# A change to a kernel

A Trainium2 kernel in raw Bass. Each change is traced through the code before it is run; then its result is given, and at the end why.

## The inputs

The reference program's inputs, by name, type and shape:

~~~text
L0_attn_x: float32 [2, 2048, 128]
L0_attn_wq: float32 [128, 128]
L0_attn_bq: float32 [128]
L0_attn_wk: float32 [128, 128]
L0_attn_bk: float32 [128]
L0_attn_wv: float32 [128, 128]
L0_attn_bv: float32 [128]
L0_ffn_router_w: float32 [128, 8]
L0_ffn_router_b: float32 [8]
L0_ffn_expert_w: float32 [8, 128, 128]
L0_ffn_expert_b: float32 [8, 128]
L1_attn_ln1_g: float32 [128]
L1_attn_ln1_b: float32 [128]
L1_attn_ln2_g: float32 [128]
L1_attn_ln2_b: float32 [128]
L1_attn_rms_in_w: float32 [128]
L1_attn_Wq: float32 [128, 128]
L1_attn_Wk: float32 [128, 128]
L1_attn_Wv: float32 [128, 256]
L1_attn_conv_q_w: float32 [128, 4]
L1_attn_conv_k_w: float32 [128, 4]
L1_attn_conv_v_w: float32 [256, 4]
L1_attn_Wa: float32 [128, 4]
L1_attn_dt_bias: float32 [4]
L1_attn_A_log: float32 [4]
L1_attn_Wb: float32 [128, 4]
L1_attn_Wg: float32 [128, 256]
L1_attn_o_norm_w: float32 [64]
L1_attn_Wo: float32 [256, 128]
L1_attn_W2: float32 [128, 128]
L1_attn_b2: float32 [128]
L1_ffn_gate_w: float32 [128, 8]
L1_ffn_gate_b: float32 [8]
L1_ffn_w1: float32 [8, 128, 512]
L1_ffn_b1: float32 [8, 512]
L1_ffn_w2: float32 [8, 512, 128]
L1_ffn_b2: float32 [8, 128]
~~~

## The kernel

This version passes the check below. Parts that the changes do not touch are left out, as marked.

~~~python
import concourse.bass as bass
from concourse import mybir
from contextlib import ExitStack
F32 = mybir.dt.float32
F32R = mybir.dt.float32r
ALU = mybir.AluOpType
ACT = mybir.ActivationFunctionType
AX = mybir.AxisListType
P = 128
B, S, D = 2, 2048, 128
TILES = B * S // P
GT = 4
GROUPS = TILES // GT
GW = GT * P
E = 8
F = 512
FC = F // P
LN_EPS = 1e-5
def wait_alone(eng, passed, sem, value):
    eng.wait_ge(sem, value)
    eng.sem_inc(passed, 1)
class Semaphores:
    def __init__(self, ctx, nc, name):
        self.nc, self.name, self.held, self.stack = nc, name, [], ExitStack()
        ctx.callback(self.clear)
# ... lines 26 to 40 left out
class Chain:
    def __init__(self, eng, sem, passed=None):
        self.eng, self.sem, self.base, self.n, self.outer = eng, sem, 0, 0, []
        self.passed = passed
    def turn(self, i, per):
        self.outer.append((self.base, self.n, per))
        self.base, self.n = self.base + self.n + i * per, 0
    def leave(self, count):
        base, n, per = self.outer.pop()
        assert self.n == per, ("links in a pass", self.n, per)
        self.base, self.n = base, n + count * per
# ... lines 52 to 55 left out
    def link(self, ins):
        self.eng.wait_ge(self.sem, self.mark(ins))
    def link_alone(self, ins):
        wait_alone(self.eng, self.passed, self.sem, self.mark(ins))
class Front:
    def __init__(self, ctx, sem, nc, name, X, ident, neg_half, banks, psum, passed):
        self.passed = passed
        self.nc, self.X, self.ident, self.neg_half = nc, X, ident, neg_half
        self.banks, self.psum = banks, psum
        sb = lambda n, s, dt=F32: ctx.enter_context(nc.sbuf_tensor(f"{name}_{n}", s, dt))
        self.stats = sb("stats", [P, GT, 6])
        self.mv = sb("mean_var", [P, GT, 2])
        self.veps = sb("var_eps", [P, GT])
        self.rstd = sb("rstd", [P, GT])
        self.xn = sb("xn", [P, GT, D])
        self.var_ready = sem("var_ready")
        self.veps_ready = sem("veps_ready")
        self.rstd_ready = sem("rstd_ready")
        self.xn_ready = sem("xn_ready")
        self.xt_ready = sem("xt_ready")
        self.high_ready = sem("high_ready")
        self.low_ready = sem("low_ready")
    def rows(self, g):
        return self.X[:, bass.ts(g, GT), :]
    def vector_stats(self, dve, chain, g):
        nc, x = self.nc, self.rows(g)
        for t in range(GT):
            ins = nc.vector.bn_stats(self.stats[:, t, :], x[:, t, :])
        chain.link_alone(ins)
        for t in range(GT):
            ins = nc.vector.bn_aggr(self.mv[:, t, :], self.stats[:, t, :])
        ins.then_inc(self.var_ready, 1)
    def gpsimd_rstd(self, pool, g):
        nc = self.nc
        wait_alone(pool, self.passed, self.var_ready, g + 1)
        nc.gpsimd.tensor_scalar(self.veps[:], self.mv[:, :, 1], LN_EPS, None, ALU.add)\
            .then_inc(self.veps_ready, 1)
        wait_alone(pool, self.passed, self.veps_ready, g + 1)
        nc.gpsimd.tensor_tensor(self.rstd[:], self.veps[:], self.neg_half[:], ALU.pow)\
            .then_inc(self.rstd_ready, 1)
    def vector_normalize(self, dve, g, first=False):
        nc, x = self.nc, self.rows(g)
        dve.wait_ge(self.rstd_ready, g + 1)
        if not first:
            dve.wait_ge(self.xt_ready, g)
        for t in range(GT):
            ins = nc.vector.tensor_scalar(self.xn[:, t, :], x[:, t, :], self.mv[:, t, 0:1],
                                          self.rstd[:, t:t + 1], ALU.subtract, ALU.mult)
        ins.then_inc(self.xn_ready, 1)
    def tensor_transpose(self, pe, g, par):
        pe.wait_ge(self.xn_ready, g + 1)
        for t in range(GT):
            ins = self.nc.tensor.transpose(self.psum[:, self.banks[par], t * P:(t + 1) * P],
                                           self.xn[:, t, :], self.ident[:])
        ins.then_inc(self.xt_ready, 1)
    def scalar_high(self, act, g, par, high):
        act.wait_ge(self.xt_ready, g + 1)
        self.nc.scalar.activation(high, self.psum[:, self.banks[par], :], ACT.Copy)\
            .then_inc(self.high_ready, 1)
    def vector_low(self, dve, g, par, high, low):
        dve.wait_ge(self.high_ready, g + 1)
        self.nc.vector.tensor_tensor(low, self.psum[:, self.banks[par], :], high.bitcast(F32),
                                     ALU.subtract).then_inc(self.low_ready, 1)
def three_products(pe_nc, out, left, right, start=True, stop=True, skip=False):
    (lh, ll), (rh, rl) = left, right
    for n, (a, b) in enumerate(((lh, rh), (lh, rl), (ll, rh))):
        ins = pe_nc.tensor.matmul(out, a, b, start=(start and n == 0), stop=(stop and n == 2),
                                  skip_group_check=skip)
    return ins
def first_mixture(nc, name, X, ident, neg_half, psum, W, first_wait):
    with ExitStack() as ctx:
        sb = lambda n, s, dt=F32: ctx.enter_context(nc.sbuf_tensor(f"{name}_{n}", s, dt))
        sem = Semaphores(ctx, nc, name)
        fr = Front(ctx, sem, nc, name, X, ident, neg_half, (0, 1), psum, W.passed)
        xh, xl = sb("xh", [P, 2, GW], F32R), sb("xl", [P, 2, GW], F32R)
        lg, ex, eq = sb("logits", [P, GT, E]), sb("exps", [P, GT, E]), sb("eq", [P, GT, E])
# ... lines 132 to 134 left out
        LOGITS, CT, OUT = 2, 3, (4, 6)
        dve_chain = sem("dve_chain")
        logits_ready, shifted_ready, exp_ready = sem("logits_ready"), sem("shifted_ready"), sem("exp_ready")
# ... lines 138 to 176 left out
        with nc.Block() as block:
# ... lines 178 to 229 left out
            def _(pe):
                def route(g, par):
                    pe.wait_ge(fr.low_ready, g + 1)
                    for t in range(GT):
                        tok = slice(t * P, (t + 1) * P)
# ... lines 235 to 237 left out
                def experts(g, par, t, first=False):
                    tok = slice(t * P, (t + 1) * P)
                    if not (first and t < 2):
                        pe.wait_ge(experts_used, g * GT + t - 1)
                    for half in range(2):
                        cols = slice(half * 4 * D, (half + 1) * 4 * D)
# ... lines 244 to 254 left out
                def bias(g):
# ... lines 256 to 280 left out
def attention(nc, name, X, ident, neg_half, psum, W):
    SCALE = float(D) ** -0.5
# ... lines 283 to 285 left out
    with ExitStack() as ctx:
        sb = lambda n, s, dt=F32: ctx.enter_context(nc.sbuf_tensor(f"{name}_{n}", s, dt))
        sem = Semaphores(ctx, nc, name)
        fr = Front(ctx, sem, nc, name, X, ident, neg_half, (0, 1), psum, W.passed)
        xh, xl = sb("xh", [P, GW], F32R), sb("xl", [P, GW], F32R)
# ... lines 291 to 301 left out
        dve_chain = sem("dve_chain")
# ... lines 303 to 308 left out
        with nc.Block() as block:
# ... lines 310 to 365 left out
            def _(pool):
                def stage(i, j, par):
                    cols = bass.ts(j, P)
                    nc.gpsimd.tensor_copy(qsh[:, par, :], qh[:, cols])
                    nc.gpsimd.tensor_copy(qsl[:, par, :], ql[:, cols]).then_inc(staged, 1)
                with pool.Fori(0, B) as b:
                    with pool.Fori(0, GB) as j:
# ... lines 373 to 376 left out
                        nc.gpsimd.tensor_tensor(vl[:, tiles, :], v32[:], vh[:, tiles, :].bitcast(F32),
                                                ALU.subtract).then_inc(vl_ready, 1)
# ... lines 379 to 387 left out
            def _(act):
                def project(g, cols, tiles):
# ... lines 390 to 396 left out
                    nc.scalar.activation(vh[:, tiles, :], v32[:], ACT.Copy).then_inc(vh_ready, 1)
                def exps(i, par, c):
                    act.wait_ge(nbias_ready, i + 1)
                    nc.scalar.activation(prob[:, c * 512:(c + 1) * 512], psum[:, c, :], ACT.Exp,
                                         bias=nbias[:, par:par + 1], scale=SCALE,
                                         accum_out=rsum[:, par, c:c + 1]).then_inc(exp_ready, 1)
                def high(i, c):
                    act.wait_ge(pt_ready, i * NC + c + 1)
                    nc.scalar.activation(ph[:, c % 2, :], psum[:, TB[c % 2], :], ACT.Copy)\
                        .then_inc(ph_ready, 1)
# ... lines 407 to 427 left out
            def _(pe):
                def project(g):
                    fr.tensor_transpose(pe, g, 0)
                    pe.wait_ge(fr.low_ready, g + 1)
                    three_products(nc, psum[:, KB, :], (W.wkh[:], W.wkl[:]), (xh[:], xl[:])).then_inc(k_ready, 1)
                    three_products(nc, psum[:, QB, :], (W.wqh[:], W.wql[:]), (xh[:], xl[:])).then_inc(q_ready, 1)
                    for t in range(GT):
                        tok = slice(t * P, (t + 1) * P)
                        ins = three_products(nc, psum[:, VB, tok], (xh[:, tok], xl[:, tok]), (W.wvh[:], W.wvl[:]))
# ... lines 437 to 440 left out
                def scores(i, par, first=False):
                    pe.wait_ge(staged, i + 1)
                    for c in range(NC):
                        if not first:
                            pe.wait_ge(exp_ready, (i - 1) * NC + c + 1)
                        cols = slice(c * 512, (c + 1) * 512)
                        three_products(nc, psum[:, c, :], (qsh[:, par, :], qsl[:, par, :]),
                                       (kh[:, cols], kl[:, cols])).then_inc(scores_ready, 1)
                def turn(i, c):
                    pe.wait_ge(exp_ready, i * NC + c + 1)
                    for k in range(4):
                        cols = slice((c * 4 + k) * P, (c * 4 + k + 1) * P)
                        ins = nc.tensor.transpose(psum[:, TB[c % 2], k * P:(k + 1) * P], prob[:, cols], ident[:])
                    ins.then_inc(pt_ready, 1)
                def weigh(i, par, c):
                    pe.wait_ge(pl_ready, i * NC + c + 1)
                    for k in range(4):
                        tok = slice(k * P, (k + 1) * P)
                        ins = three_products(nc, psum[:, OB[par], 0:D], (ph[:, c % 2, tok], pl[:, c % 2, tok]),
# ... lines 460 to 463 left out
                def outputs(i, par):
                    turn(i, 0)
                    turn(i, 1)
                    weigh(i, par, 0)
                    turn(i, 2)
                    weigh(i, par, 1)
                    turn(i, 3)
                    weigh(i, par, 2)
                    weigh(i, par, 3)
                with pe.Fori(0, B) as b:
                    with pe.Fori(0, GB) as j:
                        project(b * GB + j)
                    pe.wait_ge(vl_ready, b * GB + GB)
                    scores(b * QT, 0, first=True)
                    with pe.Fori(0, QT // 2 - 1) as j:
                        for par in range(2):
                            scores(b * QT + j * 2 + par + 1, 1 - par)
                            outputs(b * QT + j * 2 + par, par)
# ... lines 482 to 519 stand in the diff
                chain = Chain(dve, dve_chain, W.passed)
                def vector_first(mask):
# ... lines 522 to 537 stand in the diff
                chain.link(nc.vector.tensor_tensor(one[:], lg[:], bc(top[:]), ALU.is_equal))
                vector_first(one)
                chain.link(nc.vector.scalar_tensor_tensor(tmp[:], one[:], -3e38, lg[:], ALU.mult, ALU.add))
                chain.link(nc.vector.tensor_reduce(top[:], tmp[:], AX.X, ALU.max))
                chain.link(nc.vector.tensor_tensor(two[:], tmp[:], bc(top[:]), ALU.is_equal))
                vector_first(two)
                chain.link(nc.vector.tensor_tensor(one[:], one[:], two[:], ALU.add))
                dve.wait_ge(exp_ready, 1)
                chain.link(nc.vector.tensor_tensor(one[:], one[:], ex[:], ALU.mult))
                chain.link(nc.vector.tensor_reduce(tot[:], one[:], AX.X, ALU.add))
                chain.link(nc.vector.reciprocal(top[:], tot[:]))
                nc.vector.scalar_tensor_tensor(coef[:], one[:], 0.5, bc(top[:]), ALU.mult, ALU.mult)\
                    .then_inc(coef_ready, 1)
                for g in range(GROUPS):
                    dve.wait_ge(bias_ready, g + 1)
                    x = fr.rows(g)
                    nc.vector.tensor_tensor(x, psum[:, 4 + g % 4, :].rearrange("p (t d) -> p t d", d=D), x, ALU.add)\
# ... lines 555 to 660 stand in the diff
                                              coef[:, n * TILES // 2:(n + 1) * TILES // 2, :]
                                              .rearrange("p t e -> p (t e)"), ident[:])
                ins.then_inc(ct_ready, 1)
                pe.wait_ge(coefT_ready, 1)
                pe.wait_ge(b2_loaded, TILES // 2 * 16)
                for g in range(GROUPS):
                    if g >= 4:
                        pe.wait_ge(bias_used, g - 3)
                    n, q = g // 4, g % 4
# ... lines 670 to 709 stand in the diff
KEY, VAL = H * KD, H * VD
CONV = 4
RMS_EPS = 1e-6
NQ = TILES * H
def row_stats(nc, eng, chain, stats, mv, src):
    for t in range(GT):
        ins = nc.vector.bn_stats(stats[:, t, :], src[:, t, :])
    chain.link_alone(ins)
    for t in range(GT):
        ins = nc.vector.bn_aggr(mv[:, t, :], stats[:, t, :])
    return ins
def inverse_root(nc, pool, passed, sem, count, out, src, tmp, scale, eps, power):
    nc.gpsimd.tensor_scalar(tmp, src, scale, eps, ALU.mult, ALU.add).then_inc(sem, 1)
    wait_alone(pool, passed, sem, count + 1)
    nc.gpsimd.tensor_tensor(out, tmp, power, ALU.pow).then_inc(sem, 1)
def delta_inputs(nc, X, ident, neg_half, psum, W, M):
    with ExitStack() as ctx:
        sb = lambda n, s, dt=F32: ctx.enter_context(nc.sbuf_tensor(f"in_{n}", s, dt))
        sem = Semaphores(ctx, nc, "in")
        stats, mv = sb("stats", [P, GT, 6]), sb("mv", [P, GT, 2])
# ... lines 730 to 732 left out
        hT = sb("hT", [P, GW])
        cv = sb("cv", [P, 4, GW + CONV - 1])
        acc, th = sb("acc", [P, 4, GW]), sb("th", [P, 4, GW])
        sg = sb("sg", [P, GT, VAL])
        sq2, ss2, rq, rqt = sb("sq2", [P, 2, GW]), sb("ss2", [P, 32]), sb("rq", [P, 32]), sb("rqt", [P, 32])
        fac, nh32 = sb("fac", [P, 32]), sb("nh32", [P, 32])
        dve_chain, pool_chain, act_chain = sem("dve_chain"), sem("pool_chain"), sem("act_chain")
        mv_ready, r1_ready, r2_ready, y_ready, ss_ready, r3_ready, h_ready = (
            sem(n) for n in ("mv_ready", "r1_ready", "r2_ready", "y_ready", "ss_ready", "r3_ready", "h_ready"))
# ... lines 742 to 751 left out
        with nc.Block() as block:
            @block.vector
            def _(dve):
                chain = Chain(dve, dve_chain, W.passed)
                dve.wait_ge(wloaded, 16 * M.n_loads)
                with dve.Fori(0, B) as b:
                    chain.turn(b, 1 + (GROUPS // B) * 15)
                    chain.link_alone(nc.vector.memset(cv[:, :, GW:GW + CONV - 1], 0.0))
                    with dve.Fori(0, GROUPS // B) as j:
                        chain.turn(j, 15)
                        g = b * (GROUPS // B) + j
                        x, rows = X[:, bass.ts(g, GT), :], bass.ts(g, GT)
                        row_stats(nc, dve, chain, stats, mv, x).then_inc(mv_ready, 1)
# ... lines 765 to 771 left out
                        row_stats(nc, dve, chain, stats, mv, h0).then_inc(mv_ready, 1)
# ... lines 773 to 778 left out
                        nc.vector.tensor_tensor(y[:], y[:], tiles4(M.ln1b[:]), ALU.add).then_inc(y_ready, 1)
# ... lines 780 to 782 left out
                        ins.then_inc(h_ready, 1)
                        nc.vector.tensor_copy(cv[:, :, 0:CONV - 1], cv[:, :, GW:GW + CONV - 1]).then_inc(halo_ready, 1)
# ... lines 785 to 793 left out
                        for c in range(4):
                            dve.wait_ge(th_ready, g * 4 + c + 1)
                            nc.vector.scalar_tensor_tensor(th[:, c, :], th[:, c, :], 1.0, acc[:, c, :],
                                                           ALU.add, ALU.mult).then_inc(s2_ready, 1)
# ... lines 798 to 875 left out
            def _(pe):
                with pe.Fori(0, GROUPS) as g:
# ... lines 878 to 893 left out
                    for t in range(GT):
                        tok = slice(t * P, (t + 1) * P)
# ... lines 896 to 905 left out
def delta_decays(nc, psum, M):
    with ExitStack() as ctx:
        sb = lambda n, s, dt=F32: ctx.enter_context(nc.sbuf_tensor(f"dec_{n}", s, dt))
        sem = Semaphores(ctx, nc, "dec")
# ... lines 910 to 913 left out
        dve_chain, act_ready, na_ready, pe_ready, g_ready, tot_ready = (
            sem(n) for n in ("dve_chain", "act_ready", "na_ready", "pe_ready", "g_ready", "tot_ready"))
        flat = lambda t: t[:].rearrange("p t h -> p (t h)")
# ... lines 917 to 962 left out
def delta_scan(nc, ident, psum, M):
    with ExitStack() as ctx:
        sb = lambda n, s, dt=F32: ctx.enter_context(nc.sbuf_tensor(f"sc_{n}", s, dt))
        sem = Semaphores(ctx, nc, "sc")
# ... lines 967 to 973 left out
        T, TT, X = sb("T", [P, U, 32]), sb("TT", [P, U, 32]), sb("X", [P, U, 32])
# ... lines 975 to 980 left out
        dve_chain = sem("dve_chain")
# ... lines 982 to 989 left out
        XB, YB = 0, 1
# ... lines 991 to 1000 left out
        with nc.Block() as block:
# ... lines 1002 to 1119 left out
            def _(pe):
# ... lines 1121 to 1128 left out
                with pe.Fori(0, STEPS) as i:
# ... lines 1130 to 1141 left out
                    for bb in range(B):
                        for h in range(H):
                            rows = slice(32 * h, 32 * h + 32)
# ... lines 1145 to 1156 left out
                    for u in range(U):
                        for n in (0, 2):
                            top, low = slice(32 * n, 32 * n + 32), slice(32 * n + 32, 32 * n + 64)
# ... lines 1160 to 1165 left out
                    for u in range(U):
                        for n in (0, 2):
                            top, low = slice(32 * n, 32 * n + 32), slice(32 * n + 32, 32 * n + 64)
# ... lines 1169 to 1195 left out
                    for bb in range(B):
                        mm(psum[:, 6, bb * VAL:(bb + 1) * VAL], T4[:, bb, 3, :], Sd[:, bb, :], start=(bb == 0), stop=False,
                           skip_group_check=True)
# ... lines 1199 to 1203 left out
                    for bb in range(B):
                        for h in range(H):
                            cols = slice(bb * VAL + h * VD, bb * VAL + (h + 1) * VD)
# ... lines 1207 to 1211 left out
def delta_outputs(nc, X, ident, neg_half, psum, W, M):
    with ExitStack() as ctx:
        sb = lambda n, s, dt=F32: ctx.enter_context(nc.sbuf_tensor(f"out_{n}", s, dt))
        sem = Semaphores(ctx, nc, "out")
        sq, o1 = sb("sq", [P, GT, VAL]), sb("o1", [P, GT, VAL])
        ss, r, rt, nh, half = (sb(n, [P, GT * H]) for n in ("ss", "r", "rt", "nh", "half"))
        oT, hT = sb("oT", [P, 2, GW]), sb("hT", [P, GW])
        x1, y, z = sb("x1", [P, GT, D]), sb("y", [P, GT, D]), sb("z", [P, GT, D])
        stats, mv, r2 = sb("stats", [P, GT, 6]), sb("mv", [P, GT, 2]), sb("r2", [P, GT])
        dve_chain, consts = sem("dve_chain"), sem("consts")
# ... lines 1222 to 1229 left out
        with nc.Block() as block:
            @block.vector
            def _(dve):
# ... lines 1233 to 1235 left out
                with dve.Fori(0, GROUPS) as g:
                    ch.turn(g, LINKS)
                    rows = bass.ts(g, GT)
# ... lines 1239 to 1269 left out
            def _(pool):
                nc.gpsimd.memset(nh[:], -0.5).then_inc(consts, 1)
                nc.gpsimd.memset(half[:], 0.5).then_inc(consts, 1)
                pool.wait_ge(consts, 2)
                with pool.Fori(0, GROUPS) as g:
# ... lines 1275 to 1277 left out
                    nc.gpsimd.tensor_tensor(r[:], rt[:], half[:], ALU.mult).then_inc(r_ready, 1)
# ... lines 1279 to 1281 left out
            def _(act):
                with act.Fori(0, GROUPS) as g:
                    nc.scalar.activation(sq[:], M.v[:, bass.ts(g, GT), :], ACT.Square).then_inc(sq_ready, 1)
                    act.wait_ge(ot_ready, g + 1)
                    nc.scalar.activation(oT[:], psum[:, 0:2, :], ACT.Copy).then_inc(oT_ready, 1)
                    act.wait_ge(ht_ready, g + 1)
                    nc.scalar.activation(hT[:], psum[:, 3, :], ACT.Copy).then_inc(hT_ready, 1)
# ... lines 1289 to 1291 left out
            def _(pe):
                with pe.Fori(0, GROUPS) as g:
# ... lines 1294 to 1304 left out
                    pe.wait_ge(y_ready, g + 1)
# ... lines 1306 to 1313 left out
def gated_delta(nc, X, ident, neg_half, psum, W, A):
    with ExitStack() as ctx:
        sb = lambda n, s, dt=F32: ctx.enter_context(nc.sbuf_tensor(f"gd_{n}", s, dt))
        M = Holder()
        M.passed = W.passed
        M.mean, M.rstd = sb("mean", [P, TILES, 1]), sb("rstd", [P, TILES])
# ... lines 1320 to 1325 left out
        M.wab, M.wo, M.w2 = sb("wab", [P, 2 * H]), sb("wo", [P, 2, D]), sb("w2", [P, D])
# ... lines 1327 to 1330 left out
        M.upto, M.after, M.ones = (consts[:, n * P:(n + 1) * P] for n in range(3))
        M.bmask, M.hmask = consts[:, 384:640], consts[:, 640:644]
        M.eye32, M.level = consts[:, 644:676], consts[:, 676:836].rearrange("p (l k) -> p l k", k=32)
        a = lambda n: A[f"L1_attn_{n}"]
        row = lambda n: a(n).partition_broadcast(P)
        M.loads = [
            (M.wq[:], a("Wq")), (M.wk[:], a("Wk")), (M.wv[:], a("Wv")), (M.wg[:], a("Wg")),
            (M.wab[:, 0:H], a("Wa")), (M.wab[:, H:], a("Wb")), (M.wo[:], a("Wo").rearrange("(n p) d -> p n d", p=P)),
            (M.w2[:], a("W2")), (M.ln1g[:], row("ln1_g")), (M.ln1b[:], row("ln1_b")), (M.ln2g[:], row("ln2_g")),
            (M.ln2b[:], row("ln2_b")), (M.b2[:], row("b2")), (M.rmsw[:], a("rms_in_w").unsqueeze(1)),
            (M.convw[:, 0, :], a("conv_q_w")), (M.convw[:, 1, :], a("conv_k_w")),
            (M.convw[:, 2:4, :], a("conv_v_w").rearrange("(n p) i -> p n i", p=P)), (M.onw[:], row("o_norm_w")),
            (M.dtb[:], row("dt_bias")), (M.alog[:], row("A_log")), (consts[:], A["masks"]),
        ]
        M.n_loads = len(M.loads)
        delta_inputs(nc, X, ident, neg_half, psum, W, M)
        delta_decays(nc, psum, M)
        delta_scan(nc, ident, psum, M)
        delta_outputs(nc, X, ident, neg_half, psum, W, M)
# ... lines 1350 to 1353 left out
    upto, after, ones = r <= c, r > c, np.ones((P, P))
# ... lines 1355 to 1358 left out
    level = [(((r % 32) // n) % 2 == 1) & (c32 // n == (r % 32) // n - 1) for n in (1, 2, 4, 8, 16)]
    return np.concatenate([upto, after, ones, bmask, hmask, eye] + level, axis=1).astype(np.float32)
def build(nc, A, out, phases=(0,1,2,3,4,5)):
    ctx = ExitStack()
    with ctx:
        sb = lambda n, s, dt=F32: ctx.enter_context(nc.sbuf_tensor(n, s, dt))
        sem = lambda n: ctx.enter_context(nc.semaphore(n))
        X = sb("X", [P, TILES, D])
        ident = sb("ident", [P, P])
        neg_half = sb("neg_half", [P, GT])
        psum = ctx.enter_context(nc.psum_tensor("psum", [P, 8, 512], F32))
        W = Holder()
        W.passed = sem("passed")
        rw = sb("rw", [P, E])
        W.ewh, W.ewl = sb("ewh", [P, E * D], F32R), sb("ewl", [P, E * D], F32R)
        W.rwh, W.rwl = sb("rwh", [P, E], F32R), sb("rwl", [P, E], F32R)
# ... lines 1375 to 1380 stand in the diff
        W.wql, W.wkl, W.wvl = (sb(n, [P, D], F32R) for n in ("wql", "wkl", "wvl"))
        W.bq, W.bk, W.bvb = sb("bq", [P, 1]), sb("bk", [P, 1]), sb("bvb", [P, D])
        qkvT_ready, ident_ready = sem("qkvT_ready"), sem("ident_ready")
        x_loaded, w_loaded = sem("x_loaded"), sem("w_loaded")
        consts_ready, ident_zero, ranks = sem("consts_ready"), sem("ident_zero"), sem("ranks")
        w_high, w_low = sem("w_high"), sem("w_low")
        x_dram = A["L0_attn_x"].rearrange("b (t p) d -> p (b t) d", p=P)
        with nc.sbuf_tensor("ew", [P, E * D], F32) as ew, nc.Block() as block:
            @block.sync
            def _(sp):
                sp.dma_start(ew[:].rearrange("p (e d) -> p e d", d=D),
                             A["L0_ffn_expert_w"].rearrange("e h d -> h e d")).then_inc(w_loaded, 16)
                sp.dma_start(rw[:], A["L0_ffn_router_w"]).then_inc(w_loaded, 16)
                sp.dma_start(W.rb[:], A["L0_ffn_router_b"].partition_broadcast(P)).then_inc(w_loaded, 16)
                sp.dma_start(W.eb[:], A["L0_ffn_expert_b"]).then_inc(w_loaded, 16)
                for n, w in enumerate(("wq", "wk", "wv")):
                    sp.dma_start(wraw[:, n, :], A[f"L0_attn_{w}"]).then_inc(w_loaded, 16)
                sp.dma_start(W.bq[:], A["L0_attn_bq"].unsqueeze(1)).then_inc(w_loaded, 16)
                sp.dma_start(W.bk[:], A["L0_attn_bk"].unsqueeze(1)).then_inc(w_loaded, 16)
                sp.dma_start(W.bvb[:], A["L0_attn_bv"].partition_broadcast(P)).then_inc(w_loaded, 16)
                sp.dma_start(gw[:], A["L1_ffn_gate_w"]).then_inc(w_loaded, 16)
                sp.dma_start(W.gb[:], A["L1_ffn_gate_b"].partition_broadcast(P)).then_inc(w_loaded, 16)
                sp.dma_start(b1raw[:], A["L1_ffn_b1"].rearrange("e (c p) -> (e c) p", p=P)).then_inc(w_loaded, 16)
                sp.dma_start(X[:], x_dram).then_inc(x_loaded, 16)
            @block.gpsimd
            def _(pool):
                nc.gpsimd.memset(ident[:], 0.0).then_inc(ident_zero, 1)
                pool.wait_ge(ident_zero, 1)
                nc.gpsimd.affine_select(ident[:], ident[:], [[-1, P]], ALU.not_equal, 1.0, base=0,
                                        channel_multiplier=1).then_inc(consts_ready, 1)
                nc.gpsimd.memset(neg_half[:], -0.5).then_inc(consts_ready, 1)
                for e in range(E):
                    nc.gpsimd.memset(W.rank[:, e:e + 1], float(E - e)).then_inc(consts_ready, 1)
                pool.wait_ge(x_loaded, 16)
            @block.scalar
            def _(act):
                act.wait_ge(w_loaded, 208)
                nc.scalar.activation(W.ewh[:], ew[:], ACT.Copy).then_inc(w_high, 1)
                nc.scalar.activation(W.rwh[:], rw[:], ACT.Copy).then_inc(w_high, 1)
                nc.scalar.activation(W.gwh[:], gw[:], ACT.Copy).then_inc(w_high, 1)
                act.wait_ge(b1T_ready, 1)
                nc.scalar.activation(W.b1T[:], psum[:, 1, 0:E * FC], ACT.Copy)
                act.wait_ge(qkvT_ready, 1)
                for n, h in enumerate((W.wqh, W.wkh, W.wvh)):
                    nc.scalar.activation(h[:], psum[:, 0, n * D:(n + 1) * D], ACT.Copy).then_inc(w_high, 1)
            @block.tensor
            def _(pe):
                pe.wait_ge(w_loaded, 208)
                pe.wait_ge(consts_ready, 1)
                nc.tensor.transpose(psum[:, 1, 0:E * FC], b1raw[:], ident[0:E * FC, 0:E * FC]).then_inc(b1T_ready, 1)
# ... lines 1431 to 1434 left out
            def _(dve):
                dve.wait_ge(w_high, 2)
                nc.vector.tensor_tensor(W.ewl[:], ew[:], W.ewh[:].bitcast(F32), ALU.subtract).then_inc(w_low, 1)
                nc.vector.tensor_tensor(W.rwl[:], rw[:], W.rwh[:].bitcast(F32), ALU.subtract).then_inc(w_low, 1)
                dve.wait_ge(w_high, 3)
                nc.vector.tensor_tensor(W.gwl[:], gw[:], W.gwh[:].bitcast(F32), ALU.subtract).then_inc(w_low, 1)
                dve.wait_ge(w_high, 6)
                for n, (h, l) in enumerate(((W.wqh, W.wql), (W.wkh, W.wkl), (W.wvh, W.wvl))):
                    nc.vector.tensor_tensor(l[:], psum[:, 0, n * D:(n + 1) * D], h[:].bitcast(F32),
                                            ALU.subtract).then_inc(w_low, 1)
# ... lines 1445 to 1457 left out
        with nc.Block() as block:
            @block.sync
            def _(sp):
                sp.dma_start(out.rearrange("b (t p) d -> p (b t) d", p=P), X[:]).then_inc(stored, 16)
                sp.wait_ge(stored, 16)
# ... lines 1463 to 1484 left out
~~~

## The check

Each version is built for the chip and then run in the instruction-level simulator with its race detector on. The run must end, and the outputs must be finite and agree with the reference within bounds. A version can fail by a data race, a semaphore race, a deadlock, NaN or inf, wrong values, a read of memory that it has not written, or a refusal by the build. The simulator fills memory that was never written with NaN and refuses most reads of bytes that still belong to an earlier tile. The race detector takes semaphore waits and drains, with what follows from them, as order. Queue order serves between TensorE's matmuls and transposes, except in the row-tile case below; on another engine it does not order a compute instruction's write after an earlier compute instruction's read, whatever the distance. It also counts as data races, when nothing orders them, two engines on one PSUM bank and 32-partition quadrant, reads included; two matmuls from different row tiles of one tiling mode into one bank and quadrant; and two Pool instructions in which different Q7 cores both read or both write the same 16 partitions, the cores being counted from each operand's start partition. A wait on an engine's compute instruction covers its earlier compute instructions. Most reads of SBUF or PSUM bytes last written under another tensor's name are refused, padding included.

## Change 1, to the kernel above

~~~diff
--- before.py
+++ after.py
@@ -482,38 +482,83 @@
                     scores(b * QT + QT - 1, 1)
                     outputs(b * QT + QT - 2, 0)
                     outputs(b * QT + QT - 1, 1)
+class WholeFront:
+    def __init__(self, ctx, sem, nc, name, X, ident, psum, banks, passed):
+        self.nc, self.X, self.ident, self.psum, self.banks, self.passed = nc, X, ident, psum, banks, passed
+        sb = lambda n, s, dt=F32: ctx.enter_context(nc.sbuf_tensor(f"{name}_{n}", s, dt))
+        self.stats, self.mv = sb("stats", [P, TILES, 6]), sb("mean_var", [P, TILES, 2])
+        self.veps, self.rstd, self.power = sb("var_eps", [P, TILES]), sb("rstd", [P, TILES]), sb("power", [P, TILES])
+        self.xn = sb("xn", [P, 2, GT, D])
+        self.power_ready, self.var_ready, self.veps_ready, self.rstd_ready = (
+            sem("power_ready"), sem("var_ready"), sem("veps_ready"), sem("rstd_ready"))
+        self.xn_ready, self.xt_ready = sem("xn_ready"), sem("xt_ready")
+    def rows(self, g):
+        return self.X[:, bass.ts(g, GT), :]
+    def vector_stats(self, dve, chain):
+        nc = self.nc
+        for t in range(TILES):
+            ins = nc.vector.bn_stats(self.stats[:, t, :], self.X[:, t, :])
+        chain.link(ins)
+        for t in range(TILES):
+            ins = nc.vector.bn_aggr(self.mv[:, t, :], self.stats[:, t, :])
+        ins.then_inc(self.var_ready, 1)
+        dve.wait_ge(self.rstd_ready, 1)
+    def gpsimd_rstd(self, pool):
+        nc = self.nc
+        nc.gpsimd.memset(self.power[:], -0.5).then_inc(self.power_ready, 1)
+        pool.wait_ge(self.power_ready, 1)
+        pool.wait_ge(self.var_ready, 1)
+        nc.gpsimd.tensor_scalar(self.veps[:], self.mv[:, :, 1], LN_EPS, None, ALU.add).then_inc(self.veps_ready, 1)
+        pool.wait_ge(self.veps_ready, 1)
+        nc.gpsimd.tensor_tensor(self.rstd[:], self.veps[:], self.power[:], ALU.pow).then_inc(self.rstd_ready, 1)
+    def vector_normalize(self, dve, g, par, first=False):
+        if not first:
+            dve.wait_ge(self.xt_ready, g - 1)
+        for t in range(GT):
+            tile = bass.ds(g * GT + t, 1)
+            row = lambda ap: ap.rearrange("p o d -> p (o d)")
+            ins = self.nc.vector.tensor_scalar(self.xn[:, par, t, :], row(self.X[:, tile, :]),
+                                               row(self.mv[:, tile, 0:1]), self.rstd[:, tile],
+                                               ALU.subtract, ALU.mult)
+        ins.then_inc(self.xn_ready, 1)
+    def tensor_transpose(self, pe, g, par):
+        pe.wait_ge(self.xn_ready, g + 1)
+        for t in range(GT):
+            ins = self.nc.tensor.transpose(self.psum[:, self.banks[par], t * P:(t + 1) * P],
+                                           self.xn[:, par, t, :], self.ident[:])
+        ins.then_inc(self.xt_ready, 1)
 def second_mixture(nc, name, X, ident, neg_half, psum, W, A):
     with ExitStack() as ctx:
         sb = lambda n, s, dt=F32: ctx.enter_context(nc.sbuf_tensor(f"{name}_{n}", s, dt))
         sem = Semaphores(ctx, nc, name)
-        fr = Front(ctx, sem, nc, name, X, ident, neg_half, (0, 1), psum, W.passed)
-        xh, xl = sb("xh", [P, GW], F32R), sb("xl", [P, GW], F32R)
-        allh, alll = sb("allh", [P, GROUPS, GW], F32R), sb("alll", [P, GROUPS, GW], F32R)
+        HB, YB, CT, LOGITS = (0, 1, 2, 3), (4, 5), 6, 7
+        fr = WholeFront(ctx, sem, nc, name, X, ident, psum, (0, 1), W.passed)
+        xh, xl = sb("xh", [P, GROUPS, GW], F32R), sb("xl", [P, GROUPS, GW], F32R)
+        xT = sb("xT", [P, 2, GW])
         lg, ex = sb("logits", [P, TILES, E]), sb("exps", [P, TILES, E])
         one, two, tmp = sb("one", [P, TILES, E]), sb("two", [P, TILES, E]), sb("tmp", [P, TILES, E])
         top, tot, pick = sb("top", [P, TILES]), sb("total", [P, TILES]), sb("pick", [P, TILES])
         coef = sb("coef", [P, TILES, E])
         coefT = sb("coefT", [P, 2, P])
         b2diag = sb("b2diag", [P, TILES // 2 * D])
-        diag_zero, b2_loaded = sem("diag_zero"), sem("b2_loaded")
-        raw1, raw2 = sb("raw1", [P, 2, F]), sb("raw2", [P, 2, FC, D])
+        w1, w2 = sb("w1", [P, E, F]), sb("w2", [P, E, FC * D])
         w1h, w1l = sb("w1h", [P, 2, F], F32R), sb("w1l", [P, 2, F], F32R)
-        w2h, w2l = sb("w2h", [P, 2, FC, D], F32R), sb("w2l", [P, 2, FC, D], F32R)
-        hh, hl, hf = sb("hh", [P, FC, GW], F32R), sb("hl", [P, FC, GW], F32R), sb("hf", [P, FC, GW])
-        LOGITS, CT, YB = 2, 3, (4, 5)
-        dve_chain = sem("dve_chain")
-        logits_ready, logits_used, copied = sem("logits_ready"), sem("logits_used"), sem("copied")
+        h = sb("h", [P, 2, FC, GW])
+        dve_chain, diag_zero, b2_loaded = sem("dve_chain"), sem("diag_zero"), sem("b2_loaded")
+        w1_loaded, w2_loaded = sem("w1_loaded"), sem("w2_loaded")
+        high_ready, xT_ready, low_ready, logits_ready, logits_used = (
+            sem("high_ready"), sem("xT_ready"), sem("low_ready"), sem("logits_ready"), sem("logits_used"))
         shifted_ready, exp_ready, coef_ready = sem("shifted_ready"), sem("exp_ready"), sem("coef_ready")
         ct_ready, coefT_ready, bias_ready, bias_used = (
             sem("ct_ready"), sem("coefT_ready"), sem("bias_ready"), sem("bias_used"))
-        raw_loaded = [sem("raw_loaded0"), sem("raw_loaded1")]
-        w_high, w_low, expert_done = sem("w_high"), sem("w_low"), sem("expert_done")
-        h_ready, hh_ready, hf_ready, hl_ready = sem("h_ready"), sem("hh_ready"), sem("hf_ready"), sem("hl_ready")
-        y_ready, y_used = sem("y_ready"), sem("y_used")
+        w_high, w_low = sem("w_high"), sem("w_low")
+        up_ready, h_ready, y_ready, y_used = sem("up_ready"), sem("h_ready"), sem("y_ready"), sem("y_used")
         def bc(ap):
             return ap.unsqueeze(2).to_broadcast([P, TILES, E])
         def rank():
             return W.rank[:].unsqueeze(1).to_broadcast([P, TILES, E])
+        def flat(t, g):
+            return t[:, bass.ds(g, 1), :].rearrange("p o d -> p (o d)")
         with nc.Block() as block:
             @block.vector
             def _(dve):
@@ -522,16 +567,28 @@
                     chain.link(nc.vector.tensor_tensor(mask[:], mask[:], rank(), ALU.mult))
                     chain.link(nc.vector.tensor_reduce(pick[:], mask[:], AX.X, ALU.max))
                     chain.link(nc.vector.tensor_tensor(mask[:], mask[:], bc(pick[:]), ALU.is_equal))
-                with dve.Fori(0, GROUPS) as g:
-                    chain.turn(g, 1)
-                    fr.vector_stats(dve, chain, g)
-                    fr.vector_normalize(dve, g, first=True)
-                    fr.vector_low(dve, g, 0, xh[:], xl[:])
+                def parts(g, par):
+                    dve.wait_ge(high_ready, g + 1)
+                    nc.vector.tensor_tensor(flat(xl, g), psum[:, fr.banks[par], :], flat(xh, g).bitcast(F32),
+                                            ALU.subtract).then_inc(low_ready, 1)
+                def add_logits(g, par):
                     dve.wait_ge(logits_ready, g + 1)
                     nc.vector.tensor_tensor(
-                        lg[:, bass.ts(g, GT), :], psum[:, LOGITS, 0:GT * E].rearrange("p (t e) -> p t e", e=E),
+                        lg[:, bass.ts(g, GT), :],
+                        psum[:, LOGITS - par, 0:GT * E].rearrange("p (t e) -> p t e", e=E),
                         W.gb[:].unsqueeze(1).to_broadcast([P, GT, E]), ALU.add).then_inc(logits_used, 1)
-                chain.leave(GROUPS)
+                fr.vector_stats(dve, chain)
+                fr.vector_normalize(dve, 0, 0, first=True)
+                fr.vector_normalize(dve, 1, 1, first=True)
+                parts(0, 0)
+                with dve.Fori(0, GROUPS // 2 - 1) as j:
+                    for par in range(2):
+                        fr.vector_normalize(dve, j * 2 + par + 2, par)
+                        parts(j * 2 + par + 1, 1 - par)
+                        add_logits(j * 2 + par, par)
+                parts(GROUPS - 1, 1)
+                add_logits(GROUPS - 2, 0)
+                add_logits(GROUPS - 1, 1)
                 dve.wait_ge(logits_used, GROUPS)
                 chain.link(nc.vector.tensor_reduce(top[:], lg[:], AX.X, ALU.max))
                 nc.vector.tensor_tensor(ex[:], lg[:], bc(top[:]), ALU.subtract).then_inc(shifted_ready, 1)
@@ -555,106 +612,124 @@
                         .then_inc(bias_used, 1)
                 dve.wait_ge(bias_used, GROUPS)
                 dve.sem_inc(y_used, 2)
-                def hidden(e, g):
-                    for c in range(FC):
-                        dve.wait_ge(h_ready, (e * GROUPS + g) * FC + c + 1)
-                        dve.wait_ge(hh_ready, (e * GROUPS + g) * FC + c + 1)
-                        nc.vector.tensor_scalar(hf[:, c, :], psum[:, c, :], W.b1T[:, bass.ds(e * FC + c, 1)], 0.0,
-                                                ALU.add, ALU.max).then_inc(hf_ready, 1)
                 def combine(e, g, par):
                     dve.wait_ge(y_ready, e * GROUPS + g + 1)
                     for t in range(GT):
-                        x = X[:, bass.ds(g * GT + t, 1), :].rearrange("p o d -> p (o d)")
+                        x = flat(X, g * GT + t)
                         c = coef[:, bass.ds(g * GT + t, 1), bass.ds(e, 1)].rearrange("p o d -> p (o d)")
                         ins = nc.vector.scalar_tensor_tensor(x, psum[:, YB[par], t * D:(t + 1) * D], c, x,
                                                              ALU.mult, ALU.add)
                     ins.then_inc(y_used, 1)
                 with dve.Fori(0, E) as e:
                     dve.wait_ge(y_used, e * GROUPS + 2)
-                    hidden(e, 0)
-                    with dve.Fori(0, GROUPS // 2 - 1) as j:
-                        for par in range(2):
-                            hidden(e, j * 2 + par + 1)
-                            combine(e, j * 2 + par, par)
-                    hidden(e, GROUPS - 1)
-                    combine(e, GROUPS - 2, 0)
-                    combine(e, GROUPS - 1, 1)
+                    with dve.Fori(0, GROUPS // 2) as j:
+                        combine(e, j * 2, 0)
+                        combine(e, j * 2 + 1, 1)
                 dve.wait_ge(y_used, E * GROUPS + 2)
             @block.gpsimd
             def _(pool):
+                def low(e, par):
+                    wait_alone(pool, W.passed, w_high, e + 1)
+                    nc.gpsimd.tensor_tensor(w1l[:, par, :], flat(w1, e), w1h[:, par, :].bitcast(F32),
+                                            ALU.subtract).then_inc(w_low, 1)
+                fr.gpsimd_rstd(pool)
                 nc.gpsimd.memset(b2diag[:], 0.0).then_inc(diag_zero, 1)
-                with pool.Fori(0, GROUPS) as g:
-                    fr.gpsimd_rstd(pool, g)
-                    wait_alone(pool, W.passed, fr.low_ready, g + 1)
-                    nc.gpsimd.tensor_copy(allh[:, bass.ds(g, 1), :].rearrange("p o d -> p (o d)"), xh[:])
-                    nc.gpsimd.tensor_copy(alll[:, bass.ds(g, 1), :].rearrange("p o d -> p (o d)"), xl[:])\
-                        .then_inc(copied, 1)
                 with pool.Fori(0, E // 2) as j:
-                    for par in range(2):
-                        e = j * 2 + par
-                        wait_alone(pool, W.passed, w_high, e * 2 + 2)
-                        nc.gpsimd.tensor_tensor(w1l[:, par, :], raw1[:, par, :], w1h[:, par, :].bitcast(F32),
-                                                ALU.subtract).then_inc(w_low, 1)
-                        nc.gpsimd.tensor_tensor(w2l[:, par], raw2[:, par], w2h[:, par].bitcast(F32),
-                                                ALU.subtract).then_inc(w_low, 1)
-                        with pool.Fori(0, GROUPS) as g:
-                            for c in range(FC):
-                                n = (e * GROUPS + g) * FC + c + 1
-                                wait_alone(pool, W.passed, hf_ready, n)
-                                nc.gpsimd.tensor_tensor(hl[:, c, :], hf[:, c, :], hh[:, c, :].bitcast(F32),
-                                                        ALU.subtract).then_inc(hl_ready, 1)
+                    low(j * 2, 0)
+                    low(j * 2 + 1, 1)
             @block.sync
             def _(sp):
+                for half in range(2):
+                    es = slice(half * E // 2, (half + 1) * E // 2)
+                    sp.dma_start(w1[:, es, :], A["L1_ffn_w1"][es].rearrange("e p f -> p e f")).then_inc(w1_loaded, 16)
+                for half in range(2):
+                    es = slice(half * E // 2, (half + 1) * E // 2)
+                    for e in range(es.start, es.stop):
+                        sp.dma_start(w2[:, e, :].rearrange("p (c d) -> p c d", d=D),
+                                     A["L1_ffn_w2"][e].rearrange("(c p) d -> p c d", p=P)).then_inc(w2_loaded, 16)
                 sp.wait_ge(diag_zero, 1)
                 for t in range(TILES // 2):
                     sp.dma_start(b2diag[t * E:(t + 1) * E, t * D:(t + 1) * D], A["L1_ffn_b2"])\
                         .then_inc(b2_loaded, 16)
-                def load(e, par):
-                    w1, w2 = A["L1_ffn_w1"], A["L1_ffn_w2"]
-                    sp.dma_start(raw1[:, par, :], w1[bass.ds(e, 1), :, :].rearrange("o p f -> p (o f)"))\
-                        .then_inc(raw_loaded[par], 16)
-                    sp.dma_start(raw2[:, par], w2[bass.ds(e, 1), :, :].rearrange("o (c p) d -> p (o c) d", p=P))\
-                        .then_inc(raw_loaded[par], 16)
-                load(0, 0)
-                load(1, 1)
-                with sp.Fori(1, E // 2) as j:
-                    for par in range(2):
-                        sp.wait_ge(w_low, (j * 2 + par - 2) * 2 + 2)
-                        load(j * 2 + par, par)
             @block.scalar
             def _(act):
-                with act.Fori(0, GROUPS) as g:
-                    fr.scalar_high(act, g, 0, xh[:])
+                def parts(g, par):
+                    act.wait_ge(fr.xt_ready, g + 1)
+                    nc.scalar.activation(xT[:, par, :], psum[:, fr.banks[par], :], ACT.Copy).then_inc(xT_ready, 1)
+                    nc.scalar.activation(flat(xh, g), psum[:, fr.banks[par], :], ACT.Copy).then_inc(high_ready, 1)
+                def high(e, par):
+                    nc.scalar.activation(w1h[:, par, :], flat(w1, e), ACT.Copy).then_inc(w_high, 1)
+                def hidden(e, g, par):
+                    for c in range(FC):
+                        act.wait_ge(up_ready, (e * GROUPS + g) * FC + c + 1)
+                        nc.scalar.activation(h[:, par, c, :], psum[:, HB[c], :], ACT.Relu,
+                                             bias=W.b1T[:, bass.ds(e * FC + c, 1)]).then_inc(h_ready, 1)
+                with act.Fori(0, GROUPS // 2) as j:
+                    parts(j * 2, 0)
+                    parts(j * 2 + 1, 1)
+                act.wait_ge(w1_loaded, 32)
+                high(0, 0)
                 act.wait_ge(shifted_ready, 1)
                 nc.scalar.activation(ex[:], ex[:], ACT.Exp).then_inc(exp_ready, 1)
+                high(1, 1)
                 act.wait_ge(ct_ready, 1)
                 nc.scalar.activation(coefT[:].rearrange("p a b -> p (a b)"), psum[:, CT, 0:2 * P], ACT.Copy)\
                     .then_inc(coefT_ready, 1)
-                def parts(e, j, par):
-                    act.wait_ge(raw_loaded[par], j * 32 + 32)
-                    nc.scalar.activation(w1h[:, par, :], raw1[:, par, :], ACT.Copy).then_inc(w_high, 1)
-                    nc.scalar.activation(w2h[:, par], raw2[:, par], ACT.Copy).then_inc(w_high, 1)
-                with act.Fori(0, E // 2) as j:
-                    for par in range(2):
-                        e = j * 2 + par
-                        parts(e, j, par)
-                        with act.Fori(0, GROUPS) as g:
-                            for c in range(FC):
-                                act.wait_ge(h_ready, (e * GROUPS + g) * FC + c + 1)
-                                nc.scalar.activation(hh[:, c, :], psum[:, c, :], ACT.Relu,
-                                                     bias=W.b1T[:, bass.ds(e * FC + c, 1)]).then_inc(hh_ready, 1)
+                def expert(e, par_e, ahead=True):
+                    with act.Fori(0, GROUPS // 2) as i:
+                        hidden(e, i * 2, 0)
+                        hidden(e, i * 2 + 1, 1)
+                    if ahead:
+                        high(e + 2, par_e)
+                with act.Fori(0, E // 2 - 1) as j:
+                    expert(j * 2, 0)
+                    expert(j * 2 + 1, 1)
+                expert(E - 2, 0, ahead=False)
+                expert(E - 1, 1, ahead=False)
             @block.tensor
             def _(pe):
-                with pe.Fori(0, GROUPS) as g:
-                    fr.tensor_transpose(pe, g, 0)
-                    pe.wait_ge(fr.low_ready, g + 1)
+                def logits(g, par, first=False):
+                    pe.wait_ge(xT_ready, g + 1)
+                    if not first:
+                        pe.wait_ge(logits_used, g - 1)
                     for t in range(GT):
                         tok = slice(t * P, (t + 1) * P)
-                        ins = three_products(nc, psum[:, LOGITS, t * E:(t + 1) * E],
-                                             (xh[:, tok], xl[:, tok]), (W.gwh[:], W.gwl[:]))
+                        ins = nc.tensor.matmul(psum[:, LOGITS - par, t * E:(t + 1) * E], xT[:, par, tok], W.gw[:],
+                                               start=True, stop=True)
                     ins.then_inc(logits_ready, 1)
-                    pe.wait_ge(copied, g + 1)
-                    pe.wait_ge(logits_used, g + 1)
+                fr.tensor_transpose(pe, 0, 0)
+                fr.tensor_transpose(pe, 1, 1)
+                for par in range(2):
+                    logits(par, par, first=True)
+                    pe.wait_ge(low_ready, par + 1)
+                    fr.tensor_transpose(pe, par + 2, par)
+                with pe.Fori(1, GROUPS // 2 - 1) as j:
+                    for par in range(2):
+                        logits(j * 2 + par, par)
+                        pe.wait_ge(low_ready, j * 2 + par + 1)
+                        fr.tensor_transpose(pe, j * 2 + par + 2, par)
+                logits(GROUPS - 2, 0)
+                logits(GROUPS - 1, 1)
+                pe.wait_ge(low_ready, GROUPS)
+                pe.wait_ge(logits_used, GROUPS)
+                def up(e, g, c, par_e):
+                    x = [flat(a, g) for a in (xh, xl)]
+                    cols = slice(c * P, (c + 1) * P)
+                    three_products(nc, psum[:, HB[c], :], (w1h[:, par_e, cols], w1l[:, par_e, cols]), x)\
+                        .then_inc(up_ready, 1)
+                def down(e, g, c, par):
+                    if c == 0:
+                        pe.wait_ge(y_used, e * GROUPS + g + 1)
+                    for t in range(GT):
+                        tok = slice(t * P, (t + 1) * P)
+                        ins = nc.tensor.matmul(psum[:, YB[par], tok], h[:, par, c, tok],
+                                               w2[:, bass.ds(e, 1), c * D:(c + 1) * D].rearrange("p o d -> p (o d)"),
+                                               start=(c == 0 and t == 0), stop=(c == FC - 1), skip_group_check=True)
+                    if c == FC - 1:
+                        ins.then_inc(y_ready, 1)
+                pe.wait_ge(w_low, 1)
+                for c in range(FC):
+                    up(0, 0, c, 0)
                 pe.wait_ge(coef_ready, 1)
                 for n in range(2):
                     ins = nc.tensor.transpose(psum[:, CT, n * P:(n + 1) * P],
@@ -670,40 +745,26 @@
                     nc.tensor.matmul(psum[:, 4 + g % 4, :], coefT[:, n, :], b2diag[:, q * GW:(q + 1) * GW],
                                      start=True, stop=True).then_inc(bias_ready, 1)
                 pe.wait_ge(bias_used, GROUPS)
-                def up(e, g, c, par_e):
-                    x = [a[:, bass.ds(g, 1), :].rearrange("p o d -> p (o d)") for a in (allh, alll)]
-                    cols = slice(c * P, (c + 1) * P)
-                    three_products(nc, psum[:, c, :], (w1h[:, par_e, cols], w1l[:, par_e, cols]), x)\
-                        .then_inc(h_ready, 1)
-                def down(e, g, c, par_e, par):
-                    pe.wait_ge(hl_ready, (e * GROUPS + g) * FC + c + 1)
-                    if c == 0:
-                        pe.wait_ge(y_used, e * GROUPS + g + 1)
-                    for t in range(GT):
-                        tok = slice(t * P, (t + 1) * P)
-                        ins = three_products(nc, psum[:, YB[par], tok], (hh[:, c, tok], hl[:, c, tok]),
-                                             (w2h[:, par_e, c, :], w2l[:, par_e, c, :]),
-                                             start=(c == 0 and t == 0), stop=(c == FC - 1), skip=True)
-                    if c == FC - 1:
-                        ins.then_inc(y_ready, 1)
-                def group(e, g, par_e, par, last=False):
+                pe.wait_ge(w2_loaded, E * 16)
+                def group(e, g, par, ahead):
                     for c in range(FC):
-                        if c < 2:
-                            up(e, g, c + 2, par_e)
-                        elif not last:
-                            up(e, g + 1, c - 2, par_e)
-                        down(e, g, c, par_e, par)
-                with pe.Fori(0, E // 2) as j:
-                    for par_e in range(2):
-                        e = j * 2 + par_e
-                        pe.wait_ge(w_low, e * 2 + 2)
-                        up(e, 0, 0, par_e)
-                        up(e, 0, 1, par_e)
-                        with pe.Fori(0, GROUPS // 2 - 1) as i:
-                            group(e, i * 2, par_e, 0)
-                            group(e, i * 2 + 1, par_e, 1)
-                        group(e, GROUPS - 2, par_e, 0)
-                        group(e, GROUPS - 1, par_e, 1, last=True)
+                        pe.wait_ge(h_ready, (e * GROUPS + g) * FC + c + 1)
+                        if ahead:
+                            up(*ahead[0:2], c, ahead[2])
+                        down(e, g, c, par)
+                def expert(e, par_e, last=False):
+                    with pe.Fori(0, GROUPS // 2 - 1) as i:
+                        group(e, i * 2, 0, (e, i * 2 + 1, par_e))
+                        group(e, i * 2 + 1, 1, (e, i * 2 + 2, par_e))
+                    group(e, GROUPS - 2, 0, (e, GROUPS - 1, par_e))
+                    if not last:
+                        pe.wait_ge(w_low, e + 2)
+                    group(e, GROUPS - 1, 1, None if last else (e + 1, 0, 1 - par_e))
+                with pe.Fori(0, E // 2 - 1) as j:
+                    expert(j * 2, 0)
+                    expert(j * 2 + 1, 1)
+                expert(E - 2, 0)
+                expert(E - 1, 1, last=True)
 class Holder:
     pass
 H, KD, VD = 4, 32, 64
@@ -1375,6 +1436,7 @@
         W.rb, W.rank, W.eb = sb("rb", [P, E]), sb("rank", [P, E]), sb("eb", [E, D])
         wraw = sb("wraw", [P, 3, D])
         gw, b1raw = sb("gw", [P, E]), sb("b1raw", [E * FC, P])
+        W.gw = gw
         W.gwh, W.gwl, W.gb, W.b1T = sb("gwh", [P, E], F32R), sb("gwl", [P, E], F32R), sb("gb", [P, E]), sb("b1T", [P, E * FC])
         b1T_ready = sem("b1T_ready")
         W.wqh, W.wkh, W.wvh = (sb(n, [P, D], F32R) for n in ("wqh", "wkh", "wvh"))
~~~

### Trace

1. The hunks in order.
- Hunk 1: adds `WholeFront` (statistics for all 32 tiles, `xn` with two slots, banks 0 and 1). `xh`, `xl` become `[P, GROUPS, GW]`; new `xT`, `w1`, `w2`, `h`; banks `HB` 0–3, `YB` 4 and 5, `CT` 6, `LOGITS` 7; new semaphores.
- Hunk 2: VectorE front: `parts`, `add_logits` on bank `7 - par`.
- Hunk 3: removes VectorE `hidden` and the Pool copies; Pool `low`; whole weight loads on `w1_loaded`, `w2_loaded`; ScalarE `parts`, `high`, `hidden`; TensorE `logits`, `up`, `down`, and four early `up` calls.
- Hunk 4: new `group` and `expert` on TensorE.
- Hunk 5: `W.gw = gw`.

2. Space, bytes per partition. `xh` and `xl` 16384 each, `xT` 4096, `xn` 4096, `w1` 16384, `w2` 16384, `w1h` and `w1l` 4096 each, `h` 16384, `b2diag` 8192, six `[P, 32, 8]` tensors 6144, the rest under 4000. The sum is about 116 KiB. The printed outer tensors (`X` 16384, `ewh` and `ewl` 8192, small weights) add about 31 KiB. The total near 147 KiB is far from 208 KiB.

3. Statistics. `chain.link` separates `bn_stats` from `bn_aggr`. Pool waits `power_ready` 1 and `var_ready` 1, then `veps_ready` 1 before the `pow`. VectorE waits `rstd_ready` 1 before the first normalize, which also orders its read of `mv`. The dynamic slices `self.rstd[:, tile]` and `row(self.mv[:, tile, 0:1])` are `[P, 1]` fp32 in SBUF.

4. `xn` slots. Normalize of group g waits `xt_ready >= g - 1`, the transpose of group g−2, the last reader of that slot: g=2 waits 1, g=7 waits 6. The transpose of g waits `xn_ready >= g + 1`.

5. Banks 0 and 1 in the front. Do ScalarE and VectorE meet on a bank? VectorE `parts(g)` waits `high_ready >= g + 1`, raised by the second ScalarE copy, which covers the first. The transpose of g+2 follows `pe.wait_ge(low_ready, g + 1)`, so both readers of group g are finished. TensorE transposes 0 to 3 ahead of the loop, 4 and 5 at j=1, 6 and 7 at j=2: eight groups.

6. `xT[:, par]`. ScalarE overwrites it for g+2 after `xt_ready >= g + 3`. That transpose stands behind `logits(g)` on TensorE, and a wait on it covers the earlier matmuls.

7. Logits banks. `logits(g)` waits `logits_used >= g - 1`, the `add_logits` of g−2 on the same bank. Is there a cycle? VectorE at j=0 issues normalize(2), parts(1), add_logits(0), normalize(3), parts(2), add_logits(1). parts(2) needs transpose 2, which needs `low_ready` 1 (parts(0), issued before the loop) and `xn_ready` 3, both earlier. logits(2) needs `logits_used` 1, also earlier. In the tail parts(7) needs transpose 7, which needs `low_ready` 6 from parts(5) and normalize(7) at j=2. No wait points forward. The matmul takes fp32 `xT` as 128×128 and fp32 `gw` as 128×8, both in SBUF; `gw` was loaded in the first block under its own name. Each matmul is a complete group on its own columns, so a later `start=True` clears bits and leaves data.

8. Early `up(0, 0, c, 0)`. Banks 0 and 1 are rewritten after `low_ready >= 8`. `w_low >= 1` follows Pool `low(0)`, which follows `w_high >= 1`, which follows `w1_loaded >= 32`, the full count of both loads. The `CT` transposes into bank 6 follow `logits_used >= 8`. The bias matmuls use banks 4 to 7 after `coefT_ready`, so ScalarE has left bank 6 before bias group 2. Those banks do not overlap `HB`.

9. ScalarE order: high(0), exp, high(1), the `coefT` copy, then hidden(0, 0). `ct_ready` needs `coef_ready`, which needs `exp_ready`; TensorE's wait on `w_low` 1 is met by Pool `low(0)`, which follows high(0), issued earlier. The sequence runs through.

10. `W.b1T` is now read by ScalarE only. It was written in the first block and read by ScalarE `Relu` in a later block before the change, across block ends whose barrier is not printed.

11. `HB[c]` and `h`. With n = e·8+g, `pe.wait_ge(h_ready, n*4 + c + 1)` precedes both `up` of group n+1 into bank c and `down(n, c)`, so ScalarE has read the bank and written `h`. ScalarE overwrites `h[:, par, c]` for n+2 after `up_ready` of (n+2, c). That `up` is issued in `group(n+1)`, after every `down` of group n. `up_ready` counts 4 early plus 63·4, 256 in all, matching the last wait (63·4+3+1).

12. `YB`. `down` waits `y_used >= n + 1`. With the initial `sem_inc(y_used, 2)`, combine(m) raises it to m+3, so n=2 waits 3, combine(0) on the same bank. For n=0 TensorE waits 1 on a semaphore that jumps from 0 to 2 in one increment; these lines are unchanged in value, and only one increment meets the wait. `dve.wait_ge(y_used, e*8 + 2)` orders the `X` updates between experts. The accumulation has `start` only at c=0, t=0; the other t overwrite cleared columns, the idiom that the Trainium skill page "PSUM — Partial Sum Buffer" gives for groups sharing a bank. `w2_loaded >= 128` is the full count of eight loads.

13. `w1h` slot reuse. `high(e + 2, par_e)` carries no wait of its own. Against TensorE: the last `up` of expert e is (e, 7, 3), and `hidden(e, 7)` waited `up_ready` for it just before. Against Pool `low(e)`, which reads `w1h[:, par]`: TensorE waited `w_low >= e + 1` before `up(e, 0, ·)`, and ScalarE waited on those `up` instructions, so the order follows through two waits.

14. `w1l` slot reuse. `low(e + 2)` waits `w_high >= e + 3`, raised by high(e+2), which follows all TensorE reads of expert e. Its earlier Pool write, low(e), lies earlier in the same chain. Could low(e) and low(e+1) overlap on Pool? low(0) and low(1) touch different experts and slots, all starting at partition 0. For `w_high`, the increments come from one engine, eight in all, and Pool's last wait is 8.

15. Cycle at the expert boundary? TensorE waits `w_low >= e + 2` before `group(e, 7)`. That needs high(e+1), issued after hidden(e−1, 7), long finished. For e=6 the wait is 8, from high(7), issued after expert 5 at j=2. Eight `low` calls supply it.

16. Values. The removed low halves of `h` and `w2` are replaced by plain fp32 operands, so nothing is truncated; `w2[:, e, c*D:(c+1)*D]` holds rows c·128+p, matching `h[:, par, c, tok]`. How the builder treats a register offset on an fp32 moving operand, the Trainium skill does not say.

17. Weighing. No unordered access, miscount or cycle came out of the printed lines. The riskiest new access is the unwaited `high(e + 2, par_e)` over `w1h`, closed by `act.wait_ge(up_ready, (e * GROUPS + g) * FC + c + 1)` together with `pe.wait_ge(w_low, e + 2)`. The remaining risk is a build refusal over register-indexed operands. The version is expected to pass.

Verdict before the run: it passes the check (chance of passing: 72 in 100).

### Result

The version passed the check.

## Why change 1 passed

A near version failed with a data race:

~~~text
PsumBankConflict: PSUM bank conflict (core 0): DVE READ(psum) and the earlier Activation READ(psum) both use PSUM bank 0, partitions 0-31, and nothing orders them: the earlier instruction is Activation instruction #345 and engine DVE is only synchronized with Activation instructions through #344.
Prior Instruction I-4141 : ACT Activation out=[dt.float32@ffn3_xT_set:[[1024, 128], [1, 512]]] in=[dt.float32@psum_set:[[4096, 128], [1, 512]], 0, 1, 0] func=ActivationFunctionType.Copy  update:S[ffn3_xT_ready]++1
[cut]
~~~

From that version to this one:

~~~diff
--- before.py
+++ after.py
@@ -656,6 +656,6 @@
                 def parts(g, par):
                     act.wait_ge(fr.xt_ready, g + 1)
+                    nc.scalar.activation(xT[:, par, :], psum[:, fr.banks[par], :], ACT.Copy).then_inc(xT_ready, 1)
                     nc.scalar.activation(flat(xh, g), psum[:, fr.banks[par], :], ACT.Copy).then_inc(high_ready, 1)
-                    nc.scalar.activation(xT[:, par, :], psum[:, fr.banks[par], :], ACT.Copy).then_inc(xT_ready, 1)
                 def high(e, par):
                     nc.scalar.activation(w1h[:, par, :], flat(w1, e), ACT.Copy).then_inc(w_high, 1)
~~~

The weakest place is banks 0 and 1 in the new front. ScalarE now reads each bank twice and VectorE reads it once. VectorE `parts` waits only `dve.wait_ge(high_ready, g + 1)`. This holds because the `flat(xh, g)` copy, which raises `high_ready`, is the second ScalarE read. By the check's rule, a wait on a compute instruction covers that engine's earlier compute instructions, so the `xT` copy is covered too.

The near version swapped the two copies. Its message names the `ffn3_xT_set` copy I-4141, Activation #345, on bank 0, with DVE synchronized only through #344, likely the `xh` copy. The DVE read is likely the `tensor_tensor` into `flat(xl, g)`; the message is cut before naming it.

The deciding rule is that two engines on one bank and quadrant conflict, reads included. The message applies it, and the Trainium skill page "PSUM — Partial Sum Buffer" agrees: such read pairs raised a collision error on trn2, with mostly wrong data.

`Front.vector_low` has the same wait in the passing kernel. There `scalar_high` makes one read of the bank, and that read raises `high_ready`. Neither version is shown running on a chip (not run).

The trace in hindsight. Step 5 decided it: `high_ready` is "raised by the second ScalarE copy, which covers the first".

Step 2 is false in its sums: "about 116 KiB" recounts to 115,456 bytes, about 113 KiB, and "near 147 KiB" to about 144 KiB. The margin to 208 KiB stands.

Step 17 ranked `high(e + 2, par_e)` as riskiest. Its closing waits recount correctly, but the near version broke at the place of step 5.

Step 10 rested on unprinted ordering between blocks for `W.b1T`. The pass settles that, and the build doubt over register-indexed operands in steps 16 and 17, for the build and the simulator alone.

To carry over. When a change adds a second read of a PSUM bank on one engine, check that the semaphore another engine waits on before reading that bank covers the last of those reads, as it does when it is raised by that read or by a later compute instruction of the same engine.
